# A change to a kernel

A Trainium2 kernel in raw Bass. Each change is traced through the code before it is run; then its result is given, and at the end why.

## The inputs

The reference program's inputs, by name, type and shape:

~~~text
L0_attn_x: float32 [2, 1024, 128]
L0_attn_Wq: float32 [128, 128]
L0_attn_Wk: float32 [128, 128]
L0_attn_Wv: float32 [128, 128]
L0_attn_Wbeta: float32 [128, 32]
L0_attn_bbeta: float32 [32]
L0_attn_Wo: float32 [128, 128]
L0_attn_bo: float32 [128]
L0_attn_ln_gamma: float32 [128]
L0_attn_ln_beta: float32 [128]
L0_ffn_router_w: float32 [8, 128]
L0_ffn_w1: float32 [8, 128, 512]
L0_ffn_w2: float32 [8, 512, 128]
L0_c: float32 [2, 128]
L0_wmod: float32 [128, 768]
~~~

## The kernel

This version passes the check below. Parts that the changes do not touch are left out, as marked.

~~~python
import numpy as np
import concourse.bass as bass
from concourse import mybir
from contextlib import ExitStack
F32 = mybir.dt.float32
BF16 = mybir.dt.bfloat16
U32 = mybir.dt.uint32
ALU = mybir.AluOpType
ACT = mybir.ActivationFunctionType
AX = mybir.AxisListType
P = 128
B, S, DM = 2, 1024, 128
H, DH, C = 16, 8, 2
HC = H * C
# ... lines 15 to 22 left out
TG = 4
GPB = S // (TG * P)
GROUPS = B * GPB
BLK = 32
BPT = P // BLK
SUB = 8
NSUB = BLK // SUB
HG = 4
NHG = H // HG
E1 = DH + 1
HALF = H // 2
SW = HALF * E1
HP = BLK // (C * DH)
PW = HP * E1
NB = TG * BPT
GT = TG * P
RW = DM + 2
CM = CAP - 1
CT = CM // P
ARENA = 24064
ROWS = 12 * 512
CH = (CT + 1) // 2 * P
# ... lines 45 to 51 stand in the diff
    COL[_n] = slice(_at, _at + _w)
    _at += _w
NCONST = _at
WALL = 3 * DM + HC
ROWV = 3 * DM + HC
def constants():
    c = np.zeros((P, NCONST), np.float32)
    p = np.arange(P)
    r, t = p[:, None], p[None, :]
    same = r // BLK == t // BLK
    c[:, COL["ident"]] = np.eye(P)
    for i in range(NSUB):
        ref = (t // BLK) * BLK + i * SUB
        plus = same & (r >= ref) & (r <= t)
        minus = same & (r < ref) & (r > t)
        c[:, COL["gk"]][:, i * P:(i + 1) * P] = plus.astype(np.float32) - minus
        c[:, COL["kbias"]][:, i] = np.where(p % BLK < (i + 1) * SUB, 0.0, -1e4)
        c[:, COL["qmask"]][:, i] = (p % BLK) // SUB == i
# ... lines 70 to 76 stand in the diff
    c[:, COL["spread"]] = r % (HALF * C) == t // DH
    col = np.arange(TG * 2 * BPT)[None, :] // BPT
    c[:, COL["tile_half"]] = (p // (HALF * C))[:, None] == col
    c[:, COL["blk"]] = (p // BLK)[:, None] == np.arange(BPT)[None, :]
    inv = (1.0 / 10000.0 ** (np.arange(0, DH, 2, dtype=np.float32) / np.float32(DH))).astype(np.float32)
    ang = (np.arange(S, dtype=np.float32)[:, None] * inv[None, :]).astype(np.float32)
    tab = lambda f: np.tile(f(ang).astype(np.float32).reshape(S // P, P, ROPE_HALF).transpose(1, 0, 2).reshape(P, -1), (1, B))
    c[:, COL["cos"]] = tab(np.cos)
    c[:, COL["sin"]] = tab(np.sin)
    c[:, COL["keep"]] = (np.arange(GROUPS) % GPB != 0)[None, :]
    c[:, COL["iota"]] = np.arange(NE)[None, :]
    tok = np.arange(TG)[None, :, None] * P + p[:, None, None]
    c[:, COL["pid"]] = (TOPK * tok + np.arange(TOPK)[None, None, :]).reshape(P, -1)
# ... lines 90 to 93 left out
class Event:
    def __init__(self, sem, per, ahead):
        self.sem, self.per, self.ahead = sem, per, per if ahead else 0
    def now(self, step, k=None):
        return step * self.per + (self.ahead + (self.per if k is None else k))
    def before(self, step, k=None):
        assert self.ahead
        return step * self.per + (self.per if k is None else k)
# ... lines 102 to 108 left out
def program(nc, x_d, wall_d, wo_d, rows_d, rwt_d, w1_d, w2_d, ct_d, wmod_d, const_d, bo_d, out_d):
# ... lines 110 to 119 left out
    with ctx:
        def sb(name, shape, dt=F32):
            return ctx.enter_context(nc.sbuf_tensor(name, shape, dt))
        def sem(name):
            return ctx.enter_context(nc.semaphore(name))
        ahead_of = {"dve": [], "act": [], "pe": [], "pool": [], "sp": []}
        def event(name, per, ahead=None):
            e = Event(sem(name), per, ahead)
            if ahead:
                ahead_of[ahead].append(e)
            return e
        const = sb("const", [P, NCONST])
        K = {n: const[:, s] for n, s in COL.items()}
# ... lines 133 to 138 stand in the diff
        wo = sb("wo", [P, DM])
        rwt = sb("rwt", [P, NE])
        wmod = sb("wmod", [P, 6 * DM])
        cT = sb("cT", [P, B])
        c_e = sb("c_e", [P, B])
        c_s = sb("c_s", [P, B])
        c_silu = sb("c_silu", [P, B])
        c_rep = sb("c_rep", [P, B, P])
# ... lines 147 to 156 left out
        def carver():
            at = [0]
            def carve(*shape):
                n = int(np.prod(shape))
                v = arena[:, at[0]:at[0] + n]
                at[0] += n
                assert at[0] <= ARENA
# ... lines 164 to 184 left out
        sums = sb("sums", [P, TG * 2, BPT])
        fk = sb("fk", [P, TG, HC, NSUB])
        ex = sb("ex", [P, 3 * TG * HC + TG * 2 * BPT])
        dec = sb("dec", [P, TG * 2 * BPT])
        fq = sb("fq", [P, TG * HC, NSUB])
        m1 = carve(TG, 2 * H, ROPE_HALF)
        m2 = carve(TG, 2 * H, ROPE_HALF)
        m3 = carve(TG, 2 * H, ROPE_HALF)
        m4 = carve(TG, 2 * H, ROPE_HALF)
        rot = carve(TG, 2 * H, DH)
        rmin = carve(TG, 2 * H, DH)
        rexp = carve(TG, 2 * H, DH)
        phi = carve(TG, 2 * H, DH)
        qi = carve(TG, H, C, DH)
        ks = carve(TG, H, C, DH)
        v1 = sb("v1", [P, TG, H, E1])
        vx = carve(TG, BPT, H * E1)
        qx = carve(TG, BPT, HG, BLK)
        fqx = carve(TG, BPT, HG, BLK)
        kT = sb("kT", [P, GT])
        fkT = sb("fkT", [P, GT])
# ... lines 206 to 214 stand in the diff
        yT = sb("yT", [P, GT])
        z3 = sb("z3", [P, TG, DM])
        x2 = sb("x2", [P, TG, DM])
        n2 = sb("n2", [P, TG, DM])
        h2T = sb("h2T", [P, GT])
        gh = sb("gh", [P, TG, DM])
        row = sb("row", [P, TG, TOPK, RW])
# ... lines 222 to 246 left out
        lastO = sb("lastO", [P, NE])
        lastR = sb("lastR", [NE, DM])
        bT = carve(2, CAP)
        hid = carve(2, FT, CAP)
        meta = sb("meta", [P, 2, CT, 2])
        orow = carve(2, CT, DM)
        yb = carve(GROUPS, TG, TOPK, DM)
# ... lines 254 to 261 stand in the diff
        T7 = ps[:, 7, :]
        O_ps = ps[:, 6, 0:H * E1]
        U_ps = ps[:, 7, 0:2 * BPT * PW].rearrange("p (a j w) -> p a j w", a=2, w=PW)
        s_const, s_wall, s_vec, s_c, s_wmod = sem("const_in"), sem("wall_in"), sem("vec_in"), sem("c_in"), sem("wmod_in")
        s_small = sem("small_weights_in")
        s_ms = sem("memsets")
        s_bo = sem("bo_in")
# ... lines 269 to 277 left out
        s_trib = sem("tri_done")
# ... lines 279 to 312 left out
        vx_done = event("vx_done", BPT)
        tq = event("q_T_ps", 1)
        tfq = event("fq_T_ps", 1)
        tk = event("k_T_ps", 1)
        tfk = event("fk_T_ps", 1)
        tqi = event("qi_T_ps", 2)
        qx_done = event("qx_done", 1)
        fqx_done = event("fqx_done", 1)
# ... lines 321 to 329 stand in the diff
        sbd_done = event("state_masked", TG)
        att_ps = event("attention_ps", TG, "pe")
        den_done = event("den_done", TG)
        rden_done = event("rden_done", TG)
        y_done = event("y_done", TG, "dve")
        yT_ps = event("yT_ps", 1)
        yT_done = event("yT_done", 1)
# ... lines 337 to 387 left out
        def rope_table(name, g):
            v = K[name].rearrange("p (g t d) -> p g t d", g=GROUPS, t=TG)[:, bass.ds(g, 1), :, :]
            return v.rearrange("p g t d -> p (g t) d").unsqueeze(2).to_broadcast([P, TG, 2 * H, ROPE_HALF])
        def row_bank(u, a):
            return ps[:, 4 + (u * CT + a) % 4, :]
        def output_gate(g):
            return gate_b[:].rearrange("p b g c -> p (b g) c")[:, g:g + 1, :].to_broadcast([P, TG, DM])
        block = ctx.enter_context(nc.Block())
        def apart(eng):
            eng.sem_inc(s_apart, 1)
# ... lines 398 to 467 left out
        def _(pool):
            g_ = nc.gpsimd
            g_.memset(half_neg[:], -0.5).then_inc(s_ms, 1)
            g_.memset(ones_row[:], 1.0).then_inc(s_ms, 1)
            g_.memset(ones_col[:], 1.0).then_inc(s_ms, 1)
            g_.memset(ones_b[:], 1.0).then_inc(s_ms, 1)
            start_ahead(pool, "pool")
            pool.wait_ge(s_ms, 4)
            def inv_std(p, n):
                pool.wait_ge(stats_b.sem, stats_b.now(p.g, p.stats + (n + 1) * (2 * p.n + 1)))
                g_.tensor_tensor(rstd[:, 0, p.lo:p.hi], ve[:, 0, p.lo:p.hi], half_neg[:, 0, p.lo:p.hi], ALU.pow).then_inc(rstd_done.sem, 1)
            def gated_rows(p):
                pool.wait_ge(row_done.sem, row_done.now(p.step, 1))
                g_.tensor_tensor(gh[:, p.lo:p.hi], row[:, p.lo:p.hi, 0, 0:DM], group_table(gate_b, p.g, p.n), ALU.mult).then_inc(gh_done.sem, 1)
            def dispatch(p):
# ... lines 483 to 487 left out
                apart(pool)
# ... lines 489 to 492 left out
            def group_table(v, g, tiles=TG):
                return v[:].rearrange("p b g c -> p (b g) c")[:, bass.ds(g, 1), :].to_broadcast([P, tiles, DM])
            def rows_of(v, g):
                return v[:, bass.ds(g, 1), :].rearrange("p g (t c) -> p (g t) c", c=DM)
            def rope_products(g):
                pool.wait_ge(raw_done.sem, raw_done.now(g))
                uv = raw[:, :, 0:2 * DM].rearrange("p t (h r d) -> p t h r d", r=2, d=ROPE_HALF)
                g_.tensor_tensor(m3[:], uv[:, :, :, 0, :], rope_table("sin", g), ALU.mult).then_inc(rope_b.sem, 1)
                g_.tensor_tensor(m4[:], uv[:, :, :, 1, :], rope_table("cos", g), ALU.mult).then_inc(rope_b.sem, 1)
            def residual_bias(g):
# ... lines 503 to 505 left out
                g_.tensor_tensor(x_, x_, group_table(attn_b, g), ALU.add).then_inc(xb_done.sem, 1)
            def query_factors(g):
                pool.wait_ge(ex_done.sem, ex_done.now(g))
                g_.tensor_tensor(fq[:], ex[:, 0:TG * HC].unsqueeze(2).to_broadcast([P, TG * HC, NSUB]),
                                 K["qmask"].unsqueeze(1).to_broadcast([P, TG * HC, NSUB]), ALU.mult).then_inc(fq_done.sem, 1)
            def keys_decayed(g):
                pool.wait_ge(phi_done.sem, phi_done.now(g))
                for t in range(TG):
# ... lines 514 to 527 stand in the diff
                    pool.wait_ge(att_ps.sem, att_ps.now(g, t - 1))
                else:
                    pool.wait_ge(att_ps.sem, att_ps.before(g, TG - 1 + t))
                pairs = [P, BPT * 2, SW // PW, PW]
                g_.tensor_tensor(sbd[:, t % 2].rearrange("p j a (h w) -> p (j a) h w", w=PW),
                                 state[:, BPT * t:BPT * (t + 1)].rearrange("p j a w -> p (j a) w").unsqueeze(2).to_broadcast(pairs),
# ... lines 534 to 544 stand in the diff
                    residual_bias(n)
                    pool.wait_ge(u_ps.sem, u_ps.now(g))
# ... lines 547 to 556 stand in the diff
                else:
                    inv_std(half_a, 0)
                    inv_std(half_a, 1)
                    inv_std(half_b, 0)
                    inv_std(half_b, 1)
                    dispatch(half_a)
                    dispatch(half_b)
                    gated_rows(half_a)
                    gated_rows(half_b)
            for n, at in enumerate((slice(1, 2), slice(2, GROUPS + 1))):
                pool.wait_ge(stats_a.sem, stats_a.now(0 if n == 0 else GROUPS - 1))
                g_.tensor_tensor(rstd[:, at], ve[:, at], half_neg[:, at], ALU.pow).then_inc(s_rstd, 1)
            pool.wait_ge(s_const, 16)
# ... lines 570 to 578 stand in the diff
                pool_body(g, True)
            pool_body(GROUPS - 1, False)
            with pool.Fori(0, NE // 2) as i:
                for u in range(2):
                    for a in range(CT):
                        pool.wait_ge(r_done[u].sem, r_done[u].now(i, a + 1))
                        apart(pool)
                        pool.indirect_dma_start(pair_d, bass.IndirectOffsetOnAxis(ap=meta[:, u, a, 0:1].bitcast(U32), axis=0),
# ... lines 587 to 590 left out
            for n, g in enumerate(POOL_OUT):
                pool.wait_ge(s_yb[g], 16)
                g_.tensor_tensor(ys[:, g], yb[:, g, :, 0, :], yb[:, g, :, 1, :], ALU.add).then_inc(s_pys, 1)
                pool.wait_ge(s_pys, n + 1)
                g_.tensor_tensor(ys[:, g], ys[:, g], output_gate(g), ALU.mult).then_inc(s_pyg, 1)
                pool.wait_ge(s_pyg, n + 1)
                g_.tensor_tensor(yo[:, g].rearrange("p t c -> p (t c)"), ys[:, g].rearrange("p t c -> p (t c)"), X[:, g], ALU.add).then_inc(s_pyo, 1)
        @block.scalar
        def _(act):
            a_ = nc.scalar
# ... lines 601 to 603 left out
            a_.activation(c_e[:], c_s[:], ACT.Exp, scale=-1.0).then_inc(s_ce, 1)
            def layer_input(g):
                act.wait_ge(n1T.sem, n1T.now(g))
                act.wait_ge(s_modc_sb, 3)
                a_.activation(hT[:], T4, ACT.Identity, bias=modc[:, 0, bass.ds(g, 1)], scale=modc[:, 1, bass.ds(g, 1)]).then_inc(hT_done.sem, 1)
            def projections(g):
                for t in range(TG):
                    act.wait_ge(proj.sem, proj.now(g, t + 1))
                    a_.copy(raw[:, t, :], ps[:, 5 - t % 2, 0:WALL]).then_inc(raw_done.sem, 1)
            def softplus(g):
                act.wait_ge(zclamp.sem, zclamp.now(g))
                a_.activation(ze[:], zl[:], ACT.Exp, scale=-1.0).then_inc(zexp.sem, 1)
                act.wait_ge(zexp.sem, zexp.now(g))
                a_.activation(zn[:], ze[:], ACT.Ln, bias=1.0).then_inc(zln.sem, 1)
            def factors(g):
                act.wait_ge(expo_ps.sem, expo_ps.now(g))
                for i in range(NSUB):
                    f = a_.activation(fk[:].rearrange("p t h i -> p (t h) i")[:, :, i], T5[:, i * TG * HC:(i + 1) * TG * HC],
                                      ACT.Exp, bias=K["kbias"][:, i:i + 1])
                f.then_inc(fk_done.sem, 1)
                a_.activation(ex[:], T4[:, 0:3 * TG * HC + TG * 2 * BPT], ACT.Exp, scale=-1.0).then_inc(ex_done.sem, 1)
            def feature_exp(g):
                act.wait_ge(rmin_done.sem, rmin_done.now(g))
                a_.activation(rexp[:], rmin[:], ACT.Exp).then_inc(rexp_done.sem, 1)
            def query_factors_T(g):
                act.wait_ge(tfq.sem, tfq.now(g))
                for j in range(HG):
                    f = a_.mul(fqx[:, :, :, j, :].rearrange("p t b s -> p (t b) s"),
                               T5.rearrange("p (n s) -> p n s", s=BLK), K["hmask"][:, j:j + 1])
                f.then_inc(fqx_done.sem, 1)
            def keys_T(g):
                act.wait_ge(tk.sem, tk.now(g))
                a_.copy(kT[:], T4).then_inc(kT_done.sem, 1)
            def values(g):
                act.wait_ge(s_dms, 1)
                act.wait_ge(raw_done.sem, raw_done.now(g))
                a_.copy(v1[:, :, :, 0:DH], raw[:, :, 2 * DM:3 * DM].rearrange("p t (h d) -> p t h d", d=DH)).then_inc(v1_done.sem, 1)
                act.wait_ge(v1_done.sem, v1_done.now(g))
                for j in range(BPT):
                    a_.mul(vx[:, :, j, :], v1[:].rearrange("p t h e -> p t (h e)"), K["blk"][:, j:j + 1]).then_inc(vx_done.sem, 1)
            def queries_T(g):
                for a, bank in enumerate((T4, T5)):
# ... lines 646 to 657 stand in the diff
            def second_input(p):
                act.wait_ge(n2T.sem, n2T.now(p.step))
                at = bass.ds(p.g, 1)
                a_.activation(h2T[:, p.lo * P:p.hi * P], p.T_n[:, p.lo * P:p.hi * P], ACT.Identity, bias=modc[:, 2, at], scale=modc[:, 3, at]).then_inc(h2T_done.sem, 1)
            def pair_rows(p):
                act.wait_ge(h2_ps.sem, h2_ps.now(p.step))
                act.wait_ge(rows_left.sem, rows_left.before(p.g))
                for k in range(TOPK):
                    a_.copy(row[:, p.lo:p.hi, k, 0:DM], p.T_h.rearrange("p (t c) -> p t c", c=DM)[:, p.lo:p.hi]).then_inc(row_done.sem, 1)
            def gap(p):
                act.wait_ge(dl_done.sem, dl_done.now(p.step))
                a_.activation(de[:, p.lo:p.hi], dl[:, p.lo:p.hi], ACT.Exp).then_inc(de_done.sem, 1)
            def act_body(g, more):
                n = g + 1
                act.wait_ge(o_ps.sem, o_ps.before(g))
                act.wait_ge(hT_done.sem, hT_done.now(g))
                a_.activation(h_keep[:], hT[:], ACT.Identity, bias=bo_col[:], scale=1.0).then_inc(keep_done.sem, 1)
# ... lines 675 to 723 left out
            with act.Fori(0, NE // 2) as i:
                for u in range(2):
                    for f in range(FT):
                        for n, (c0, cn) in enumerate(NHALF):
                            k = 2 * f + n
                            act.wait_ge(up_ps[u].sem, up_ps[u].now(i, k + 1))
                            if k == 0:
                                act.wait_ge(r_ps[u].sem, r_ps[u].before(i))
                            a_.activation(hid[:, u, f, c0:c0 + cn], ps[:, k % 4, 0:cn], ACT.Silu).then_inc(hid_done[u].sem, 1)
        @block.vector
        def _(dve):
# ... lines 735 to 739 left out
            v_.memset(v1[:, :, :, DH:E1], 1.0).then_inc(s_dms, 1)
# ... lines 741 to 744 left out
            def layernorm(src, at, done, first, lo=0, hi=TG, ready=None):
                for t in range(lo, hi):
                    if ready:
                        dve.wait_ge(*ready(t))
                    v_.bn_stats(st6[:, at, t, :], src[:, t, :]).then_inc(done, 1)
                for t in range(lo, hi):
                    dve.wait_ge(done, first + (t - lo + 1))
                    apart(dve)
                    v_.bn_aggr(mv[:, at, t, :], st6[:, at, t, :]).then_inc(done, 1)
                dve.wait_ge(done, first + 2 * (hi - lo))
                v_.tensor_scalar(ve[:, at, lo:hi], mv[:, at, lo:hi, 1], LN_EPS, None, ALU.add).then_inc(done, 1)
# ... lines 756 to 760 left out
            def normalised(g):
                dve.wait_ge(s_rstd, 1 if isinstance(g, int) else 2)
                at = bass.ds(g + 1, 1)
                for t in range(TG):
                    v_.tensor_scalar(n1[:, t, :], rows_of(X, g)[:, t, :], mv[:, at, t, 0:1].rearrange("p a o -> p (a o)"),
                                     rstd[:, at, t], ALU.subtract, ALU.mult).then_inc(n1_done.sem, 1)
            def decay_logits(g):
                dve.wait_ge(raw_done.sem, raw_done.now(g))
                v_.tensor_tensor(zn[:], raw[:, :, 3 * DM:WALL], vecs[:, 3 * DM:ROWV].unsqueeze(1).to_broadcast([P, TG, HC]), ALU.add).then_inc(zadd.sem, 1)
                dve.wait_ge(zadd.sem, zadd.now(g))
                v_.tensor_scalar(zl[:], zn[:], -30.0, None, ALU.max).then_inc(zclamp.sem, 1)
            def rope_products(g):
                uv = raw[:, :, 0:2 * DM].rearrange("p t (h r d) -> p t h r d", r=2, d=ROPE_HALF)
                v_.tensor_tensor(m1[:], uv[:, :, :, 0, :], rope_table("cos", g), ALU.mult).then_inc(rope_a.sem, 1)
                v_.tensor_tensor(m2[:], uv[:, :, :, 1, :], rope_table("sin", g), ALU.mult).then_inc(rope_a.sem, 1)
            def rates(g):
                dve.wait_ge(zln.sem, zln.now(g))
                v_.tensor_scalar(rate[:], zn[:], float(-np.log(0.999)), float(-np.log(0.001)), ALU.max, ALU.min).then_inc(rate_done.sem, 1)
                dve.wait_ge(rate_done.sem, rate_done.now(g))
            def block_rates(g):
                dve.wait_ge(sum_ps.sem, sum_ps.now(g))
                v_.tensor_tensor(sums[:], T4[:, 448:448 + BPT].unsqueeze(1).to_broadcast([P, TG * 2, BPT]),
                                 K["tile_half"].rearrange("p (a b) -> p a b", b=BPT), ALU.mult).then_inc(sums_done.sem, 1)
# ... lines 784 to 791 left out
            def features(g):
# ... lines 793 to 797 left out
                for t in range(TG):
                    f = ex[:, (TG + t) * HC:(TG + t + 1) * HC].rearrange("p (h c) -> p h c", c=C)
                    v_.tensor_tensor(qi[:, t], phi[:, t, 0:H, :].unsqueeze(2).to_broadcast([P, H, C, DH]),
                                     f.unsqueeze(3).to_broadcast([P, H, C, DH]), ALU.mult).then_inc(qi_done.sem, 1)
            def queries_T(g):
                dve.wait_ge(tq.sem, tq.now(g))
                for j in range(HG):
                    f = v_.tensor_scalar(qx[:, :, :, j, :].rearrange("p t b s -> p (t b) s"),
                                         T4.rearrange("p (n s) -> p n s", s=BLK), K["hmask"][:, j:j + 1], None, ALU.mult)
                f.then_inc(qx_done.sem, 1)
            def factors_T(g):
                dve.wait_ge(tfk.sem, tfk.now(g))
                v_.tensor_copy(fkT[:], T5).then_inc(fkT_done.sem, 1)
            def kept_decays(g):
                dve.wait_ge(ex_done.sem, ex_done.now(g))
                v_.tensor_copy(dec[:], ex[:, 3 * TG * HC:3 * TG * HC + TG * 2 * BPT]).then_inc(dec_done.sem, 1)
            def states(g, t, first=False):
                dve.wait_ge(u_ps.sem, u_ps.now(g, t + 1))
                for j in range(BPT):
                    n = BPT * t + j
                    for a in range(2):
# ... lines 819 to 822 left out
                            dve.wait_ge(dec_done.sem, dec_done.now(g))
                        else:
                            dve.wait_ge(carry_done.sem, carry_done.now(g - 1))
                            dve.wait_ge(dec_done.sem, dec_done.now(g))
                        if n == NB - 1 and a == 0:
                            dve.wait_ge(sbd_done.sem, sbd_done.now(g, 1))
                        at = (2 * t + a) * BPT + j
# ... lines 830 to 843 stand in the diff
                v_.tensor_scalar(den[:, t, :], ov_[:, :, DH], DEN_EPS, None, ALU.add).then_inc(den_done.sem, 1)
                dve.wait_ge(den_done.sem, den_done.now(g, t + 1))
                v_.reciprocal(rden[:, t, :], den[:, t, :]).then_inc(rden_done.sem, 1)
                dve.wait_ge(rden_done.sem, rden_done.now(g, t + 1))
                v_.tensor_tensor(y[:, t], ov_[:, :, 0:DH], rden[:, t, :].unsqueeze(2).to_broadcast([P, H, DH]), ALU.mult).then_inc(y_done.sem, 1)
            def own_norm(p):
                dve.wait_ge(o_ps.sem, o_ps.now(p.step))
                layernorm(p.T_o.rearrange("p (t c) -> p t c", c=DM), 0, stats_b.sem, stats_b.now(p.g, p.stats), p.lo, p.hi)
                ag = attn_g[:].rearrange("p b g c -> p (b g) c")[:, bass.ds(p.g, 1), :].rearrange("p a c -> p (a c)")
                for t in p.tiles:
                    v_.scalar_tensor_tensor(z3[:, t, :], p.T_o[:, t * P:(t + 1) * P], mv[:, 0, t, 0:1], ag, ALU.subtract, ALU.mult).then_inc(z3_done.sem, 1)
                dve.wait_ge(rstd_done.sem, rstd_done.now(p.step, 1))
                dve.wait_ge(xb_done.sem, xb_done.now(p.g))
                for t in p.tiles:
                    dve.wait_ge(z3_done.sem, z3_done.now(p.g, t + 1))
                    v_.scalar_tensor_tensor(x2[:, t, :], z3[:, t, :], rstd[:, 0, t:t + 1], rows_of(X, p.g)[:, t, :], ALU.mult, ALU.add).then_inc(x2_done.sem, 1)
# ... lines 860 to 862 left out
            def second_norm(p):
                dve.wait_ge(rstd_done.sem, rstd_done.now(p.step, 2))
                for t in p.tiles:
                    v_.tensor_scalar(n2[:, t, :], x2[:, t, :], mv[:, 0, t, 0:1], rstd[:, 0, t:t + 1], ALU.subtract, ALU.mult).then_inc(n2_done.sem, 1)
            def choice(p):
                at = slice(p.lo, p.hi)
                dve.wait_ge(lg_ps.sem, lg_ps.now(p.step))
                v_.tensor_copy(lg[:, at], p.T_l[:, 0:TG * NE].rearrange("p (t e) -> p t e", e=NE)[:, at]).then_inc(lg_done.sem, 1)
                dve.wait_ge(lg_done.sem, lg_done.now(p.step))
                apart(dve)
                for t in p.tiles:
                    v_.max(mx[:, t, :], lg[:, t, :]).then_inc(mx_done.sem, 1)
                for t in p.tiles:
                    dve.wait_ge(mx_done.sem, mx_done.now(p.g, t + 1))
                    apart(dve)
                    v_.max_index(ix[:, t, :], mx[:, t, :], lg[:, t, :]).then_inc(ix_done.sem, 1)
                v_.tensor_tensor(dl[:, at], mx[:, at, 1], mx[:, at, 0], ALU.subtract).then_inc(dl_done.sem, 1)
                dve.wait_ge(ix_done.sem, ix_done.now(p.g, p.hi))
                v_.tensor_copy(ef[:, at], ix[:, at, 0:TOPK]).then_inc(choice_steps.sem, 1)
# ... lines 882 to 884 left out
                v_.tensor_tensor(oh[:, at], K["iota"].unsqueeze(1).unsqueeze(1).to_broadcast([P, p.n, TOPK, NE]),
                                 ef[:, at].unsqueeze(3).to_broadcast([P, p.n, TOPK, NE]), ALU.is_equal).then_inc(choice_steps.sem, 1)
                dve.wait_ge(choice_steps.sem, choice_steps.now(p.step, 2))
                v_.tensor_tensor(msk[:, at], oh[:, at, 0, :], oh[:, at, 1, :], ALU.add).then_inc(choice_steps.sem, 1)
# ... lines 889 to 892 left out
            def slot(p):
                at = slice(p.lo, p.hi)
                dve.wait_ge(rk_ps.sem, rk_ps.now(p.step))
                rkv = p.T_l[:, 64:64 + TG * NE].rearrange("p (t e) -> p t e", e=NE)
                for k in range(TOPK):
                    f = v_.tensor_tensor(rm[:, at, k, :], oh[:, at, k, :], rkv[:, at], ALU.mult)
                f.then_inc(slot_steps.sem, 1)
                dve.wait_ge(slot_steps.sem, slot_steps.now(p.step, 1))
                v_.tensor_reduce(rk[:, at], rm[:, at], AX.X, ALU.add).then_inc(slot_steps.sem, 1)
                dve.wait_ge(slot_steps.sem, slot_steps.now(p.step, 2))
                v_.tensor_scalar(ov[:, at], rk[:, at], float(CAP), 1e6, ALU.is_ge, ALU.mult).then_inc(slot_steps.sem, 1)
                v_.scalar_tensor_tensor(sl[:, at], ef[:, at], float(CAP), rk[:, at], ALU.mult, ALU.add).then_inc(slot_steps.sem, 1)
                dve.wait_ge(slot_steps.sem, slot_steps.now(p.step, 4))
                dve.wait_ge(rows_left.sem, rows_left.before(p.g))
                v_.tensor_tensor(idx[:, at], sl[:, at], ov[:, at], ALU.add).then_inc(idx_done.sem, 1)
            def weights(p):
                at = slice(p.lo, p.hi)
                dve.wait_ge(de_done.sem, de_done.now(p.step))
                v_.tensor_scalar(dp[:, at], de[:, at], 1.0, None, ALU.add).then_inc(slot_steps.sem, 1)
                dve.wait_ge(slot_steps.sem, slot_steps.now(p.step, 5))
                v_.reciprocal(w0[:, at], dp[:, at]).then_inc(slot_steps.sem, 1)
                dve.wait_ge(slot_steps.sem, slot_steps.now(p.step, 6))
                v_.tensor_copy(row[:, at, 0, DM + 1], w0[:, at]).then_inc(wrow_done.sem, 1)
                v_.tensor_tensor(row[:, at, 1, DM + 1], w0[:, at], de[:, at], ALU.mult).then_inc(wrow_done.sem, 1)
                v_.tensor_copy(row[:, at, :, DM:DM + 1].bitcast(U32).rearrange("p t k o -> p t (k o)"), pid[:, at]).then_inc(prow_done.sem, 1)
# ... lines 918 to 921 left out
            def dve_body(g, more):
# ... lines 923 to 938 left out
                if more:
                    dve.wait_ge(st_done.sem, st_done.now(g))
                    v_.tensor_scalar(state[:, 0], state[:, 0], K["keep"][:, bass.ds(n, 1)], None, ALU.mult).then_inc(carry_done.sem, 1)
# ... lines 942 to 987 left out
            v_.tensor_tensor(c_silu[:], cT[:], c_e[:], ALU.mult).then_inc(s_csilu, 1)
            dve.wait_ge(s_csilu, 1)
            v_.tensor_copy(c_rep[:], c_silu[:].unsqueeze(2).to_broadcast([P, B, P])).then_inc(s_crep, 1)
            dve.wait_ge(s_vecp, 1)
            v_.tensor_copy(vecs[:], ps[:, 1, 0:ROWV]).then_inc(s_vecs, 1)
            dve.wait_ge(s_modc, 1)
            mc = ps[:, 0, 0:4 * B].rearrange("p (j b) -> p j b", b=B)
            for b in range(B):
                v_.tensor_copy(modc[:, :, b * GPB:(b + 1) * GPB], mc[:, :, b:b + 1].to_broadcast([P, 4, GPB])).then_inc(s_modc_sb, 1)
            dve.wait_ge(s_modc_sb, 2)
            v_.tensor_scalar(modc[:, 1:4:2, :], modc[:, 1:4:2, :], 1.0, None, ALU.add).then_inc(s_modc_sb, 1)
            for g in range(1, GROUPS):
                statistics(g)
# ... lines 1001 to 1008 stand in the diff
            rotated(0)
            dve.wait_ge(s_modb, 1)
            for b in range(B):
                v_.tensor_copy(mod_b[:, b], ps[:, 2 + 4 * b:4 + 4 * b, :].rearrange("p w n -> p (w n)")[:, 0:6 * DM]).then_inc(s_gate, 1)
            features(0)
            kept_decays(0)
            queries_T(0)
# ... lines 1016 to 1022 left out
            v_.tensor_scalar(gsign[:], gv, 0.0, 2.0, ALU.is_ge, ALU.mult).then_inc(s_gate, 1)
            v_.tensor_scalar(gates[:], gv, -1.0, 0.25, ALU.mult, ALU.max).then_inc(s_gate, 1)
# ... lines 1025 to 1027 left out
            for n in range(2):
                v_.scalar_tensor_tensor(gates[:, :, n, :], gsign[:, :, n, :], -1.0, gabs[:, :, n, :], ALU.add, ALU.mult).then_inc(s_gate, 1)
            dve.wait_ge(s_gate, 7)
            dve.wait_ge(s_vecs, 1)
            def per_group(v):
                return v.unsqueeze(2).to_broadcast([P, B, GPB, DM])
            for out_, j in ((attn_g, 1), (attn_b, 2)):
                v_.tensor_tensor(out_[:], per_group(gates[:, :, 0, :]),
                                 vecs[:, j * DM:(j + 1) * DM].unsqueeze(1).unsqueeze(1).to_broadcast([P, B, GPB, DM]), ALU.mult).then_inc(s_tables, 1)
# ... lines 1037 to 1045 left out
            def slots_T(u, i, e):
                dve.wait_ge(bT_ps[u].sem, bT_ps[u].now(i))
                dve.wait_ge(up_ps[u].sem, up_ps[u].before(i))
                v_.tensor_copy(bT[:, u, 0:512], ps[:, 0, :]).then_inc(bT_done[u].sem, 1)
                v_.tensor_copy(bT[:, u, 512:CM], ps[:, 1, 0:P]).then_inc(bT_done[u].sem, 1)
# ... lines 1051 to 1053 left out
            def slot_meta(u, i):
                dve.wait_ge(xb_in[u].sem, xb_in[u].now(i))
                dve.wait_ge(outs_left[u].sem, outs_left[u].before(i))
                v_.tensor_copy(meta[:, u], xb[:, u, :, DM:RW]).then_inc(meta_done[u].sem, 1)
            def rows(u, i, lo, hi):
                if lo == 0:
                    dve.wait_ge(meta_done[u].sem, meta_done[u].now(i))
                    dve.wait_ge(outs_left[u].sem, outs_left[u].before(i))
                for a in range(lo, hi):
                    dve.wait_ge(r_ps[u].sem, r_ps[u].now(i, a + 1))
                    v_.tensor_scalar(orow[:, u, a, :], row_bank(u, a)[:, 0:P], meta[:, u, a, 1:2], None, ALU.mult).then_inc(r_done[u].sem, 1)
            def last_products(u, i):
                dve.wait_ge(w2_in[u].sem, w2_in[u].now(i))
                dve.wait_ge(hid_done[u].sem, hid_done[u].now(i))
                v_.tensor_scalar(last_p[:, u], w2t[:, u, 0, :], hid[:, u, 0, CM:CAP], None, ALU.mult).then_inc(last_done[u].sem, 1)
                for f in range(1, FT):
                    dve.wait_ge(last_done[u].sem, last_done[u].now(i, f))
                    v_.scalar_tensor_tensor(last_p[:, u], w2t[:, u, f, :], hid[:, u, f, CM:CAP], last_p[:, u], ALU.mult, ALU.add).then_inc(last_done[u].sem, 1)
# ... lines 1072 to 1089 left out
            v_.tensor_scalar(lastR[:], T4[0:NE, 0:P], lastx[:, DM + 1:RW], None, ALU.mult).then_inc(s_lastR, 2)
            for n, g in enumerate(VECTOR_OUT):
# ... lines 1092 to 1094 left out
                v_.tensor_tensor(ys[:, g], ys[:, g], output_gate(g), ALU.mult).then_inc(s_yg, 1)
# ... lines 1096 to 1098 left out
        def _(pe):
            mm = nc.tensor.matmul
# ... lines 1101 to 1103 left out
            mm(ps[:, 1, 0:ROWV], ones_row[:], vec_row[:], start=True, stop=True).then_inc(s_vecp, 1)
            pe.wait_ge(s_wmod, 16)
            pe.wait_ge(s_csilu, 1)
            for n, j in enumerate((0, 1, 3, 4)):
                f = mm(ps[:, 0, n * B:(n + 1) * B], wmod[:, j * DM:(j + 1) * DM], c_silu[:], start=True, stop=True)
# ... lines 1109 to 1111 left out
            def tr(out, in_, **kw):
# ... lines 1113 to 1118 left out
            def project(g):
                pe.wait_ge(hT_done.sem, hT_done.now(g))
                for t in range(TG):
                    if t >= 2:
                        pe.wait_ge(raw_done.sem, raw_done.now(g, t - 1))
                    mm(ps[:, 5 - t % 2, 0:WALL], hT[:, t * P:(t + 1) * P], wall[:], start=True, stop=True).then_inc(proj.sem, 1)
            def exponents(g):
# ... lines 1126 to 1128 left out
                mm(T4[:, 448:448 + BPT], rv, K["blk"], start=True, stop=True).then_inc(sum_ps.sem, 1)
                for i in range(NSUB):
                    f = mm(T5[:, i * TG * HC:(i + 1) * TG * HC], K["gk"][:, i * P:(i + 1) * P], rv, start=True, stop=True)
                f.then_inc(expo_ps.sem, 1)
                pe.wait_ge(sums_done.sem, sums_done.now(g))
                for i, n in enumerate(("own", "cq", "ck")):
                    mm(T4[:, i * TG * HC:(i + 1) * TG * HC], K[n], rv, start=True, stop=True)
                mm(T4[:, 3 * TG * HC:3 * TG * HC + TG * 2 * BPT], K["spread"], sums[:].rearrange("p a b -> p (a b)"),
                   start=True, stop=True).then_inc(expo_ps.sem, 1)
            def query_T(g):
                pe.wait_ge(phi_done.sem, phi_done.now(g))
                pe.wait_ge(ex_done.sem, ex_done.now(g))
                for t in range(TG):
                    f = tr(T4[:, t * P:(t + 1) * P], phi[:, t, 0:H, :].rearrange("p h d -> p (h d)"))
# ... lines 1143 to 1148 left out
            def key_T(g):
                pe.wait_ge(qx_done.sem, qx_done.now(g))
                for t in range(TG):
                    f = tr(T4[:, t * P:(t + 1) * P], phi[:, t, H:2 * H, :].rearrange("p h d -> p (h d)"))
# ... lines 1153 to 1157 left out
            def decayed_query_T(g):
# ... lines 1159 to 1161 left out
                for a in range(2):
                    for t in range(TG):
                        f = tr(ps[:, 4 + a, t * P:(t + 1) * P], qi[:, t, a * HALF:(a + 1) * HALF].rearrange("p h c d -> p (h c d)"))
                    f.then_inc(tqi.sem, 1)
            def attention(g, t):
                if t == 0:
                    pe.wait_ge(qiT_done.sem, qiT_done.now(g))
                pe.wait_ge(sbd_done.sem, sbd_done.now(g, t + 1))
                pe.wait_ge(y_done.sem, y_done.now(g, t) if t else y_done.before(g))
                for j in range(BPT):
                    for a in range(2):
                        mm(O_ps[j * BLK:(j + 1) * BLK, a * SW:(a + 1) * SW], qiT[:, a, t * P + j * BLK:t * P + (j + 1) * BLK],
# ... lines 1174 to 1184 stand in the diff
                if t:
                    pe.wait_ge(st_done.sem, st_done.now(g, 2 * t * BPT))
                else:
                    if not first:
                        pe.wait_ge(z3_done.sem, z3_done.now(g - 1))
                    pe.wait_ge(vx_done.sem, vx_done.now(g))
                    pe.wait_ge(ks_done.sem, ks_done.now(g))
                for a in range(2):
                    for c in range(HALF // HP):
                        h = a * HALF + c * HP
                        f = mm(U_ps[c * 32:(c + 1) * 32, a, :, :], ks[:, t, h:h + HP].rearrange("p h c d -> p (h c d)"),
# ... lines 1196 to 1215 stand in the diff
            def output_T(p):
                pe.wait_ge(y_done.sem, y_done.now(p.g, p.hi))
                for t in p.tiles:
                    f = tr(p.T_y[:, t * P:(t + 1) * P], y[:, t].rearrange("p h d -> p (h d)"))
                f.then_inc(yT_ps.sem, 1)
            def input_back(p):
                if p.T_o is T7:
                    pe.wait_ge(st_done.sem, st_done.now(p.g))
                pe.wait_ge(keep_done.sem, keep_done.now(p.g))
                for t in p.tiles:
                    mm(p.T_o[:, t * P:(t + 1) * P], h_keep[:, t * P:(t + 1) * P], ident, start=(t == p.lo), stop=False,
                       skip_group_check=True)
            def out_project(p):
                pe.wait_ge(yT_done.sem, yT_done.now(p.step))
                for t in p.tiles:
                    f = mm(p.T_o[:, t * P:(t + 1) * P], yT[:, t * P:(t + 1) * P], wo[:], start=False, stop=True,
                           skip_group_check=True)
# ... lines 1233 to 1238 left out
            def route(p):
                pe.wait_ge(h2T_done.sem, h2T_done.now(p.step))
                for t in p.tiles:
                    f = mm(p.T_l[:, t * NE:(t + 1) * NE], h2T[:, t * P:(t + 1) * P], rwt[:], start=True, stop=True)
# ... lines 1243 to 1246 left out
            def ranks(p):
# ... lines 1248 to 1250 left out
                mm(rk_o, tri_b[:], msk[:, p.lo:p.hi].rearrange("p t e -> p (t e)"), start=True, stop=False)
                mm(rk_o, ones_b[:], pre[:, p.lo:p.hi, :].rearrange("p t e -> p (t e)"), start=False, stop=True).then_inc(rk_ps.sem, 1)
            def pe_body(g, more):
                n = g + 1
                tile_ahead(g, 2)
                if more:
                    pe.wait_ge(slot_steps.sem, slot_steps.before(g))
                    pe.wait_ge(row_done.sem, row_done.before(g))
# ... lines 1259 to 1282 left out
                else:
                    pe.wait_ge(slot_steps.sem, slot_steps.before(g))
                    pe.wait_ge(row_done.sem, row_done.before(g))
# ... lines 1286 to 1297 left out
                    route(half_b)
                    ranks(half_b)
            norm_T(0)
            project(0)
            pe.wait_ge(s_crep, 1)
            for b in range(B):
                mm(ps[:, 2 + 4 * b, :], c_rep[:, b, :], wmod[:, 0:512], start=True, stop=True)
# ... lines 1305 to 1311 stand in the diff
            decayed_query_T(0)
            pe.wait_ge(s_gate, 2)
            adds(0, 0, first=True)
            scores(0, 0)
            tile_ahead(0, 1)
            attention(0, 0)
            with pe.Fori(0, GROUPS - 1) as g:
                pe_body(g, True)
            pe_body(GROUPS - 1, False)
            def slots_T(u, i):
                pe.wait_ge(xb_in[u].sem, xb_in[u].now(i))
                if u == 0:
                    pe.wait_ge(bT_done[1].sem, bT_done[1].before(i))
                    pe.wait_ge(hid_done[1].sem, hid_done[1].before(i, 2 * FT - 2))
# ... lines 1326 to 1328 left out
                for a in range(CT):
                    f = tr(ps[:, a // 4, (a % 4) * P:(a % 4 + 1) * P], xb[:, u, a, 0:DM])
                f.then_inc(bT_ps[u].sem, 1)
            def up(u, i):
                pe.wait_ge(w1_in[u].sem, w1_in[u].now(i))
                pe.wait_ge(bT_done[u].sem, bT_done[u].now(i))
                for f in range(FT):
                    for n, (c0, cn) in enumerate(NHALF):
# ... lines 1337 to 1341 left out
                        elif k >= 2:
                            pe.wait_ge(hid_done[1].sem, hid_done[1].before(i, 2 * FT - 3 + k))
                        mm(ps[:, k % 4, 0:cn], w1t[:, u, f * P:(f + 1) * P], bT[:, u, c0:c0 + cn], start=True, stop=True).then_inc(up_ps[u].sem, 1)
            def down(u, i):
# ... lines 1346 to 1348 left out
                else:
                    pe.wait_ge(r_done[1].sem, r_done[1].before(i))
                for a in range(CT):
                    if a >= 4:
                        pe.wait_ge(r_done[u].sem, r_done[u].now(i, a - 3))
                    for f in range(FT):
                        pe.wait_ge(hid_done[u].sem, hid_done[u].now(i, 2 * f + 1 + (a * P >= CH)))
                        m = mm(row_bank(u, a)[:, 0:P], hid[:, u, f, a * P:(a + 1) * P], w2t[:, u, f, :], start=(f == 0), stop=(f == FT - 1))
                    if a == CT - 1:
                        pe.wait_ge(last_done[u].sem, last_done[u].now(i))
                        m = mm(row_bank(u, a)[:, P:P + 1], last_p[:, u], ones_col[:], start=True, stop=True)
# ... lines 1360 to 1374 left out
def kernel(**inputs):
    import concourse.bacc as _bacc
    from concourse.bass_utils import run_bass_kernel_spmd as _run
    a = {k: np.asarray(v) for k, v in inputs.items()}
    arrays = {
        "x": a["L0_attn_x"],
        "wall": np.concatenate([a["L0_attn_Wq"], a["L0_attn_Wk"], a["L0_attn_Wv"], a["L0_attn_Wbeta"]], axis=1),
        "wo": a["L0_attn_Wo"],
        "rows": np.concatenate([a["L0_attn_bo"], a["L0_attn_ln_gamma"], a["L0_attn_ln_beta"], a["L0_attn_bbeta"]])[None, :],
# ... lines 1384 to 1391 left out
    arrays = {f"in_{k}": np.ascontiguousarray(v) for k, v in arrays.items()}
# ... lines 1393 to 1398 left out
~~~

## The check

Each version is built for the chip and then run in the instruction-level simulator with its race detector on. The run must end, and the outputs must be finite and agree with the reference within bounds. A version can fail by a data race, a semaphore race, a deadlock, NaN or inf, wrong values, a read of memory that it has not written, or a refusal by the build. The simulator fills memory that was never written with NaN and refuses most reads of bytes that still belong to an earlier tile.

## Change 1, to the kernel above

~~~diff
--- before.py
+++ after.py
@@ -45,7 +45,7 @@
 NHALF = [(0, CH), (CH, CAP - CH)]
 FT = FF // P
 _widths = [("ident", P), ("gk", NSUB * P), ("own", P), ("cq", P), ("ck", P), ("kbias", NSUB),
-           ("qmask", NSUB), ("causal", BLK), ("hmask", HG), ("smask", SW), ("tri", P), ("spread", P), ("tile_half", TG * 2 * BPT), ("blk", BPT),
+           ("qmask", NSUB), ("later", P), ("row32", BLK), ("hmask", HG), ("smask", SW), ("tri", P), ("spread", P), ("tile_half", TG * 2 * BPT), ("blk", BPT),
            ("cos", GROUPS * TG * ROPE_HALF), ("sin", GROUPS * TG * ROPE_HALF), ("keep", GROUPS), ("iota", NE), ("pid", TG * TOPK)]
 COL, _at = {}, 0
 for _n, _w in _widths:
@@ -70,7 +70,8 @@
     c[:, COL["own"]] = (r // SUB == t // SUB) & (r <= t)
     c[:, COL["cq"]] = same & (r <= t)
     c[:, COL["ck"]] = same & (r > t)
-    c[:, COL["causal"]] = (p % BLK)[:, None] <= np.arange(BLK)[None, :]
+    c[:, COL["later"]] = np.where(r % BLK > t % BLK, -2.0 ** 100, 0.0)
+    c[:, COL["row32"]] = r % BLK == np.arange(BLK)[None, :]
     c[:, COL["hmask"]] = (p // DH % HG)[:, None] == np.arange(HG)[None, :]
     c[:, COL["smask"]] = (p // (C * DH))[:, None] == (np.arange(SW) // E1)[None, :]
     c[:, COL["tri"]] = r < t
@@ -133,6 +134,8 @@
         ident = K["ident"]
         tri_b = sb("tri_b", [P, P], BF16)
         ones_b = sb("ones_b", [P, P], BF16)
+        later_b = sb("later_b", [P, P], BF16)
+        row32_b = sb("row32_b", [P, BLK], BF16)
         ones_row = sb("ones_row", [1, P])
         vec_row = sb("vec_row", [1, ROWV])
         wall = sb("wall", [P, WALL])
@@ -206,9 +209,8 @@
         qiT = sb("qiT", [P, 2, GT])
         state = carve(NB, 2, PW)
         sbd = carve(2, BPT, 2, SW)
-        s_sb = sb("s_sb", [P, 2, 2, 2 * P])
-        s_mk = sb("s_mk", [P, 2, 4 * HG, BLK])
-        wts = sb("wts", [P, 2, 4 * HG, BLK])
+        s_sb = sb("s_sb", [P, 2, NHG, P])
+        wts = sb("wts", [P, 2, H, BLK])
         den = sb("den", [P, TG, H])
         rden = sb("rden", [P, TG, H])
         y = sb("y", [P, TG, H, DH])
@@ -254,8 +256,10 @@
         ys = carve(GROUPS, TG, DM)
         yo = carve(GROUPS, TG, DM)
         ps = ctx.enter_context(nc.psum_tensor("ps", [P, 8, 512], F32))
-        S_ps = ps[:, 0:4:2, 0:2 * P]
-        D_ps = ps[:, 1:4:2, 0:2 * P]
+        def S_ps(t):
+            return ps[:, 0:NHG, (t % 2) * 2 * P:(t % 2) * 2 * P + P]
+        def D_ps(t):
+            return ps[:, 0:NHG, (t % 2) * 2 * P + P:(t % 2 + 1) * 2 * P]
         T4 = ps[:, 4, :]
         T5 = ps[:, 5, :]
         T6 = ps[:, 6, :]
@@ -321,9 +325,9 @@
         kT_done = event("kT_done", 1)
         fkT_done = event("fkT_done", 1)
         qiT_done = event("qiT_done", 2)
-        sd_group = event("sd_head_groups", NHG * TG, "pe")
+        s_scored = event("s_scored", TG)
+        d_scored = event("d_scored", TG)
         s_copied = event("s_copied", TG, "act")
-        s_masked = event("s_masked", TG, "pool")
         w_done = event("weights_done", TG, "dve")
         u_ps = event("u_ps", TG)
         st_done = event("state_done", 2 * NB, "dve")
@@ -514,14 +518,6 @@
                     f = ex[:, (2 * TG + t) * HC:(2 * TG + t + 1) * HC].rearrange("p (h c) -> p h c", c=C)
                     g_.tensor_tensor(ks[:, t], phi[:, t, H:2 * H, :].unsqueeze(2).to_broadcast([P, H, C, DH]),
                                      f.unsqueeze(3).to_broadcast([P, H, C, DH]), ALU.mult).then_inc(ks_done.sem, 1)
-            def mask_scores(g, t):
-                pool.wait_ge(s_copied.sem, s_copied.now(g, t + 1))
-                if t >= 2:
-                    pool.wait_ge(w_done.sem, w_done.now(g, t - 1))
-                else:
-                    pool.wait_ge(w_done.sem, w_done.before(g, TG - 1 + t))
-                g_.tensor_tensor(s_mk[:, t % 2], s_sb[:, t % 2].rearrange("p a (h t) -> p (a h) t", t=BLK),
-                                 K["causal"].unsqueeze(1).to_broadcast([P, H, BLK]), ALU.mult).then_inc(s_masked.sem, 1)
             def mask_states(g, t):
                 pool.wait_ge(st_done.sem, st_done.now(g, made(BPT * t + BPT - 1, 1)))
                 if t >= 2:
@@ -534,11 +530,9 @@
                                  K["smask"].rearrange("p (h w) -> p h w", w=PW).unsqueeze(1).to_broadcast(pairs), ALU.mult).then_inc(sbd_done.sem, 1)
             def pool_body(g, more):
                 n = g + 1
-                mask_scores(g, 2)
                 mask_states(g, 2)
                 if more:
                     rope_products(n)
-                mask_scores(g, 3)
                 mask_states(g, 3)
                 if more:
                     query_factors(n)
@@ -547,10 +541,8 @@
                     keys_decayed(n)
                 if more:
                     inv_std(whole(g), 0)
-                    mask_scores(n, 0)
                     inv_std(whole(g), 1)
                     mask_states(n, 0)
-                    mask_scores(n, 1)
                     gated_rows(whole(g))
                     mask_states(n, 1)
                     dispatch(whole(g))
@@ -570,9 +562,7 @@
             rope_products(0)
             query_factors(0)
             keys_decayed(0)
-            mask_scores(0, 0)
             mask_states(0, 0)
-            mask_scores(0, 1)
             mask_states(0, 1)
             residual_bias(0)
             with pool.Fori(0, GROUPS - 1) as g:
@@ -646,12 +636,12 @@
                     act.wait_ge(tqi.sem, tqi.now(g, a + 1))
                     a_.copy(qiT[:, a, :], bank).then_inc(qiT_done.sem, 1)
             def copy_scores(g, t):
-                act.wait_ge(sd_group.sem, sd_group.now(g, NHG * (t + 1)))
+                act.wait_ge(s_scored.sem, s_scored.now(g, t + 1))
                 if t >= 2:
-                    act.wait_ge(s_masked.sem, s_masked.now(g, t - 1))
+                    act.wait_ge(w_done.sem, w_done.now(g, t - 1))
                 else:
-                    act.wait_ge(s_masked.sem, s_masked.before(g, TG - 1 + t))
-                a_.copy(s_sb[:, t % 2], S_ps).then_inc(s_copied.sem, 1)
+                    act.wait_ge(w_done.sem, w_done.before(g, TG - 1 + t))
+                a_.copy(s_sb[:, t % 2], S_ps(t)).then_inc(s_copied.sem, 1)
             def output_T(p):
                 act.wait_ge(yT_ps.sem, yT_ps.now(p.step))
                 a_.copy(yT[:, p.lo * P:p.hi * P], p.T_y[:, p.lo * P:p.hi * P]).then_inc(yT_done.sem, 1)
@@ -830,14 +820,14 @@
                         v_.scalar_tensor_tensor(state[:, (n + 1) % NB, a, :], state[:, n, a, :], dec[:, at:at + 1],
                                                 U_ps[:, a, j, :], ALU.mult, ALU.add).then_inc(st_done.sem, 1)
             def gated(g, t):
-                dve.wait_ge(sd_group.sem, sd_group.now(g, NHG * (t + 1)))
-                dve.wait_ge(s_masked.sem, s_masked.now(g, t + 1))
+                dve.wait_ge(d_scored.sem, d_scored.now(g, t + 1))
+                dve.wait_ge(s_copied.sem, s_copied.now(g, t + 1))
                 if t >= 2:
                     dve.wait_ge(att_ps.sem, att_ps.now(g, t - 1))
                 else:
                     dve.wait_ge(att_ps.sem, att_ps.before(g, TG - 1 + t))
-                v_.tensor_tensor(wts[:, t % 2].rearrange("p (a h) t -> p a (h t)", a=2), s_mk[:, t % 2].rearrange("p (a h) t -> p a (h t)", a=2),
-                                 D_ps, ALU.mult).then_inc(w_done.sem, 1)
+                v_.scalar_tensor_tensor(wts[:, t % 2].rearrange("p (a h) t -> p a (h t)", a=NHG), s_sb[:, t % 2], 0.0,
+                                        D_ps(t), ALU.max, ALU.mult).then_inc(w_done.sem, 1)
             def normed(g, t):
                 dve.wait_ge(att_ps.sem, att_ps.now(g, t + 1))
                 ov_ = O_ps.rearrange("p (h e) -> p h e", e=E1)
@@ -1001,8 +991,10 @@
             decay_logits(0)
             dve.wait_ge(s_const, 16)
             v_.tensor_copy(tri_b[:], K["tri"]).then_inc(s_trib, 1)
+            v_.tensor_copy(later_b[:], K["later"]).then_inc(s_trib, 1)
+            v_.tensor_copy(row32_b[:], K["row32"]).then_inc(s_trib, 1)
             v_.tensor_copy(pid[:], K["pid"].rearrange("p (t k) -> p t k", k=TOPK)).then_inc(s_trib, 1)
-            dve.wait_ge(s_trib, 2)
+            dve.wait_ge(s_trib, 4)
             rope_products(0)
             rates(0)
             block_rates(0)
@@ -1174,11 +1166,10 @@
                            sbd[:, t % 2, j, a, :], start=(a == 0), stop=False, skip_group_check=True, tile_position=(0, j * BLK))
                 pe.wait_ge(w_done.sem, w_done.now(g, t + 1))
                 apart(pe)
-                for n in range(H):
-                    h = ((n % 8) // HG * 2 + n // 8) * HG + n % HG
+                for h in range(H):
                     for j in range(BPT):
                         r = slice(j * BLK, (j + 1) * BLK)
-                        f = mm(O_ps[r, h * E1:(h + 1) * E1], wts[r, t % 2, n, :], v1[r, t, h, :], start=False, stop=True,
+                        f = mm(O_ps[r, h * E1:(h + 1) * E1], wts[r, t % 2, h, :], v1[r, t, h, :], start=False, stop=True,
                                skip_group_check=True, tile_position=(j * BLK, j * BLK))
                 f.then_inc(att_ps.sem, 1)
             def adds(g, t, first=False):
@@ -1196,20 +1187,26 @@
                                vx[:, t, :, h * E1:h * E1 + PW], start=True, stop=True, tile_position=(0, c * 32))
                 f.then_inc(u_ps.sem, 1)
             def scores(g, t):
-                pe.wait_ge(s_copied.sem, s_copied.now(g, t) if t else s_copied.before(g))
-                pe.wait_ge(w_done.sem, w_done.now(g, t) if t else w_done.before(g))
+                for done in (s_copied, w_done):
+                    pe.wait_ge(done.sem, done.now(g, t - 1) if t >= 2 else done.before(g, TG - 1 + t))
                 apart(pe)
-                for hg in range(NHG):
-                    if hg >= 2:
-                        pe.wait_ge(sd_group.sem, sd_group.now(g, NHG * t + hg - 1))
-                        apart(pe)
-                    r = slice(hg * 32, hg * 32 + 32)
-                    for w, (st, mv_) in enumerate(((kT, qx), (fkT, fqx))):
-                        for j in range(BPT):
-                            f = mm(ps[j * BLK:(j + 1) * BLK, 2 * (hg % 2) + w, hg // 2 * P:(hg // 2 + 1) * P],
-                                   st[r, t * P + j * BLK:t * P + (j + 1) * BLK], mv_[r, t, j].rearrange("p h s -> p (h s)"),
-                                   start=True, stop=True, tile_position=(hg * 32, j * BLK))
-                    f.then_inc(sd_group.sem, 1)
+                def head_groups(half, w, j, st, mv_, **kw):
+                    at = (half * 2 + w) * P
+                    for hg in range(NHG):
+                        r = slice(hg * 32, hg * 32 + 32)
+                        f = mm(ps[j * BLK:(j + 1) * BLK, hg, at:at + P], st(r), mv_(r),
+                               skip_group_check=True, tile_position=(hg * 32, j * BLK), **kw)
+                    return f
+                for j in range(BPT):
+                    head_groups(t % 2, 0, j, lambda r: row32_b[r, :], lambda r: later_b[r, :], start=True, stop=False)
+                keys = lambda v, j: (lambda r: v[r, t * P + j * BLK:t * P + (j + 1) * BLK])
+                queries = lambda v, j: (lambda r: v[r, t, j].rearrange("p h s -> p (h s)"))
+                for j in range(BPT):
+                    f = head_groups(t % 2, 0, j, keys(kT, j), queries(qx, j), start=False, stop=True)
+                f.then_inc(s_scored.sem, 1)
+                for j in range(BPT):
+                    f = head_groups(t % 2, 1, j, keys(fkT, j), queries(fqx, j), start=True, stop=True)
+                f.then_inc(d_scored.sem, 1)
             def tile_ahead(g, t):
                 adds(g, t)
                 scores(g, t)
@@ -1305,7 +1302,7 @@
                 f = mm(ps[:, 3 + 4 * b, 0:256], c_rep[:, b, :], wmod[:, 512:768], start=True, stop=True)
             f.then_inc(s_modb, 1)
             pe.wait_ge(s_small, 32)
-            pe.wait_ge(s_trib, 2)
+            pe.wait_ge(s_trib, 4)
             exponents(0)
             query_T(0)
             key_T(0)
~~~

### Trace

1. The diff in order.
 - Constants: `causal` (32 columns) goes; `later` (128) and `row32` (32) come.
 - SBUF: `later_b` and `row32_b` in bf16 are added. `s_sb` becomes `[P, 2, NHG, P]`, `s_mk` goes, and `wts` becomes `[P, 2, H, BLK]`.
 - PSUM: `S_ps(t)` and `D_ps(t)` become 128-column pieces of banks 0 to 3.
 - Semaphores: `s_scored` and `d_scored` (TG each) replace `sd_group` and `s_masked`.
 - Pool: `mask_scores` and its six calls go.
 - ACT: `copy_scores` waits on `s_scored` and `w_done`.
 - DVE: `gated` becomes one `scalar_tensor_tensor`; two bf16 copies raise the `s_trib` count from 2 to 4.
 - PE: `attention` indexes `wts` by `h`; `scores` is rewritten; the start-up wait becomes `s_trib` 4.

2. Mask values. `later` is `np.where(r % BLK > t % BLK, -2.0 ** 100, 0.0)` and `row32` is 1 where `r % BLK` equals the column. For one row group of 32, the matmul with stationary `row32_b[r, :]` gives output row s the value `later[s, col]`. That is -2^100 where key s is after query `col % 32`, and 0 elsewhere. The old mask kept `p % BLK <= t`, the same triangle. The value -2^100 is a power of two, so bf16 holds it exactly. After the sum, `ALU.max` with 0.0 turns a masked entry into 0. Kept entries pass unchanged if the features are not negative; the lines of `features` that form `phi` are left out, so this part is not closed here.

3. Who writes the new operands? `v_.tensor_copy(later_b[:], K["later"])` and the `row32_b` copy follow `dve.wait_ge(s_const, 16)`. Four DVE instructions each add 1 to `s_trib`, and PE waits for 4 before `exponents(0)`, so the first mask matmul finds both written. Bf16 with bf16 is a consistent pair of matmul operands.

4. Shapes. `S_ps(t)` is 128 x 4 x 128, and `s_sb[:, t % 2]` is the same. `wts` viewed as `p a (h t)` with a = 4 is 128 x 4 x (4*32), equal to `D_ps(t)`. Bank hg, column h'*32+s belongs to head hg*4+h', so `wts[r, t % 2, h, :]` with plain `h` matches `v1[r, t, h, :]`. The `scalar_tensor_tensor` takes `s_sb` from SBUF and only `D_ps(t)` from PSUM, within the limit of one PSUM tensor input. On space, `s_mk` frees 4096 bytes per partition, while the constants add 512 and the bf16 pair 320, so the total falls.

5. Do row tiles collide among themselves? In `head_groups`, row tile `hg * 32` writes bank `hg`. Different row tiles therefore hit different banks, and the dropped `sd_group` wait, which separated hg 0 from hg 2 in one bank, is no longer needed for that purpose.

6. Are accumulation bits kept? For bank hg, quadrant j, the mask matmul has `start=True`, then the `kT` matmul has `start=False`, both on columns `at:at+128`. All 16 masks precede all 16 additions, and each bank and quadrant gets exactly one mask. The factor matmuls with `start=True` come later and clear bits only; the finished S data remain. The sums are sound.

7. Semaphore values. `s_copied` and `w_done` start 4 ahead. For g = 0: `scores` at t = 0 waits `before(0, 3)` = 3 and at t = 1 waits 4, both met at the start. At t = 2 it waits `now(0, 1)` = 5, tile 0 finished; at t = 3, 6, tile 1 finished. For g = 1, t = 0 the wait is 4+3 = 7, tile 2 of group 0. So PE may begin tile t while tile t-1 is still being read. The `s_sb` slot is guarded by the same `w_done` distance in `copy_scores`, and `gated` guards `wts` by `att_ps`. No byte of a half is overwritten early.

8. Bytes are disjoint, but are banks? For t = 0, S is columns 0 to 127 and D is columns 128 to 255, both in banks 0 to 3. PE issues the 16 `kT` matmuls, and the last carries `f.then_inc(s_scored.sem, 1)`. With no wait after it, PE goes on to the 16 `fkT` matmuls, `head_groups(t % 2, 1, j, ...)`, writing columns 128 to 255 of banks 0 to 3 on quadrants j = 0 to 3. ACT meanwhile passes `act.wait_ge(s_scored.sem, s_scored.now(g, t + 1))` at value 1, finds `w_done` at its initial 4 against `before(0, 3)` = 3, and runs `a_.copy(s_sb[:, t % 2], S_ps(t))`, reading banks 0 to 3 on all 128 partitions.

9. Does anything order the pair in step 8? ACT waits on `s_scored`, not `d_scored`; PE waits for `s_copied` of tile t-2 only, before the mask matmuls. The factor matmuls have no further wait. The Trainium skill's PSUM page states that two engines on one bank and 32-partition quadrant at the same time raise `PSUM_COLLISION`, even for disjoint columns, and that the guard must be by bank and quadrant rather than by address. This pair breaks that rule on the first tile. Queue order on PE gives ACT no protection.

10. Other pairs of the same kind. `scores(g, 1)` may write banks 0 to 3, columns 256 to 511, while DVE reads `D_ps(0)` in `gated`; its wait of 4 was met from the start. `copy_scores(g, t + 1)` on ACT may read these banks while `gated(g, t)` on DVE reads them, since it waits only on `w_done` of t-1. The earlier layout kept S in banks 0 and 2 and D in banks 1 and 3, had ACT wait for all head groups, and had PE wait for tile t-1's readers. All three separations are gone.

11. Removed blocks and deadlock. Every wait on `s_masked` and `sd_group` in the printed lines is replaced: `gated` waits on `s_copied` and `d_scored`, and `copy_scores` on `w_done`. The chain scores, copy, gated, attention runs forward, with reuse at distance two, so no cycle appears. The order inside the ACT and DVE bodies is left out.

12. Weighing. Shapes, space, mask, accumulation bits and counts hold as far as the lines show. The unordered accesses to banks 0 to 3 remain: first the ACT copy of S against PE's factor matmuls of the same tile, which follow each other with no wait on every tile. The values would probably come out right in a simulator that ignores banks, which is the one route to a pass. The forecast is a PSUM bank conflict reported as a race, met at tile 0 of group 0.

Verdict before the run: it fails with a data race (chance of passing: 21 in 100).

### Result

The version failed with a data race.

~~~text
PsumBankConflict: PSUM bank conflict (core 0): Activation READ(ps) and the earlier PE WRITE(ps) both use PSUM bank 0, partitions 0-31, and nothing orders them: the earlier instruction is PE instruction #91 and engine Activation is only synchronized with PE instructions through #90.
Prior Instruction I-2083 :  PE Matmult out=[dt.float32@ps_set+128:[[4096, 32], [1, 128]]] in=[dt.float32@arena_set+17280:[[24064, 32], [1, 128]], dt.float32@fkT_set:[[512, 32], [1, 32]]] start_tensor_calc=True stop_tensor_calc=True tile_size=(32, 32) tile_position=(0, 0) 
Current Instruction I-556 : ACT TensorCopy wait:S[weights_done]>=3 out=[dt.float32@s_sb_set:[[1024, 128], [1, 512]]] in=[dt.float32@ps_set:[[4096, 128], [512, 4], [1, 128]]]  update:S[s_copied]++1
~~~

## Trying a fix

Steps 8 and 9 found this: ACT's `copy_scores` read (I-556) is ordered through PE #90, not against I-2083, #91, the first `fkT` matmul, in bank 0. The copy must wait for `d_scored`. Step 10's pairs need PE to await tile t-1's readers, since both halves share banks 0 to 3.

~~~diff
--- before.py
+++ after.py
@@ -326,5 +326,4 @@
         fkT_done = event("fkT_done", 1)
         qiT_done = event("qiT_done", 2)
-        s_scored = event("s_scored", TG)
         d_scored = event("d_scored", TG)
         s_copied = event("s_copied", TG, "act")
@@ -637,5 +636,5 @@
                     a_.copy(qiT[:, a, :], bank).then_inc(qiT_done.sem, 1)
             def copy_scores(g, t):
-                act.wait_ge(s_scored.sem, s_scored.now(g, t + 1))
+                act.wait_ge(d_scored.sem, d_scored.now(g, t + 1))
                 if t >= 2:
                     act.wait_ge(w_done.sem, w_done.now(g, t - 1))
@@ -1189,5 +1188,5 @@
             def scores(g, t):
                 for done in (s_copied, w_done):
-                    pe.wait_ge(done.sem, done.now(g, t - 1) if t >= 2 else done.before(g, TG - 1 + t))
+                    pe.wait_ge(done.sem, done.now(g, t) if t else done.before(g))
                 apart(pe)
                 def head_groups(half, w, j, st, mv_, **kw):
@@ -1203,6 +1202,5 @@
                 queries = lambda v, j: (lambda r: v[r, t, j].rearrange("p h s -> p (h s)"))
                 for j in range(BPT):
-                    f = head_groups(t % 2, 0, j, keys(kT, j), queries(qx, j), start=False, stop=True)
-                f.then_inc(s_scored.sem, 1)
+                    head_groups(t % 2, 0, j, keys(kT, j), queries(qx, j), start=False, stop=True)
                 for j in range(BPT):
                     f = head_groups(t % 2, 1, j, keys(fkT, j), queries(fqx, j), start=True, stop=True)
~~~

Each tile now runs PE writes, ACT copy, DVE product, then the next tile's PE writes, so banks 0 to 3 have one ordered chain. The PE counts are those of the passing kernel, where the same waits completed, so a deadlock is unlikely. The main risk is a left-out user of banks 1 or 3 that now meets the ACT copy, or a value fault in the new mask that the conflict hid. Chance of passing: 85 in 100.

The patched version passed the check.

The pass confirms that both waits together close the reported conflict; neither hunk was run alone, and the patched version was not run on a chip. This cures the fault: ACT now copies after the last `fkT` matmul. The try says that the copy must wait for `d_scored`; a PE wait for this tile's `s_copied` before the first `fkT` matmul would order the pair as well, but with the calls in their present order it would deadlock, and it was not tried. It gives up the copy beside the factor matmuls and PE's work on tile t beside the readers of tile t-1. The column halves stay but no longer buy overlap, and in `scores` the `s_copied` wait is implied by the `w_done` wait.

## Why change 1 failed

The rule that decides the case is the PSUM page's: guard by bank and 32-partition quadrant, not by address. Before the change, `copy_scores` waited for `sd_group.now(g, NHG * (t + 1))`, all head groups, S and D together.

A chip would be harmed wherever the two overlap in time: the page measures status 1004 and mostly wrong data for the colliding reader. This kernel's timing on a chip is not run.

The trace in hindsight. The forecast before the run of change 1 was right, and steps 8 and 9 decided it. One false step: step 11 says "Every wait on `s_masked` and `sd_group` in the printed lines is replaced". Of six such wait lines (three in `copy_scores`, two in `gated`, one in `scores`) five have successors; the one inside `scores`, `sd_group.now(g, NHG * t + hg - 1)`, was dropped, as step 5 itself says.

Step 10's further pairs, PE against `gated` and ACT against `gated`, were not reported by any run. The first also passes through `adds`, which waits on `st_done`, and part of the DVE order there is left out. The patched version orders both: `scores` waits for `w_done.now(g, t)` when t is above 0, and `w_done.before(g)` at t = 0. Step 2's non-negative features rest on left-out lines; the pass of the patched version, with the same `ALU.max`, supports them in the simulator.

To carry over. When two engines use the same PSUM bank and quadrant, check that something orders each pair of their accesses, one way or the other, even where the columns differ and even where both only read. Either the reader waits for the later matmuls too, or those matmuls wait for the reader. A change that splits one completion signal into two can remove that order.
